# A change to a kernel

A Trainium2 kernel in raw Bass. Each change is traced through the code before it is run; then its result is given, and at the end why.

## The inputs

From the reference program:

~~~python
kernel_name = 'mk_cond_seq_d2_seqx_r8_93f5f1'
~~~

The reference program's inputs, by name, type and shape:

~~~text
x: float32 [32, 128, 128]
cond_2048: float32 [32, 256]
mask_BxS_ik0: int32 [32, 128]
mask_BxSx1_fk1: float32 [32, 128, 1]
L0_cond_norm_scale: float32 [128]
L0_cond_norm_bias: float32 [128]
L0_cond_Wq: float32 [128, 128]
L0_cond_bq: float32 [128]
L0_cond_Wk: float32 [128, 128]
L0_cond_bk: float32 [128]
L0_cond_Wv: float32 [128, 128]
L0_cond_bv: float32 [128]
L0_cond_film_emb_W: float32 [256, 256]
L0_cond_film_emb_b: float32 [256]
L0_cond_film_norm_scale: float32 [128]
L0_cond_film_norm_bias: float32 [128]
L0_cond_film_out_W: float32 [128, 128]
L0_cond_film_out_b: float32 [128]
L1_cond_ln_w: float32 [128]
L1_cond_ln_b: float32 [128]
L1_cond_Wq: float32 [128, 128]
L1_cond_bq: float32 [128]
L1_cond_Wk: float32 [128, 128]
L1_cond_bk: float32 [128]
L1_cond_Wv: float32 [128, 128]
L1_cond_bv: float32 [128]
L1_cond_W_emb: float32 [256, 256]
L1_cond_b_emb: float32 [256]
L1_cond_ln2_w: float32 [128]
L1_cond_ln2_b: float32 [128]
L1_cond_W_out: float32 [128, 128]
L1_cond_b_out: float32 [128]
~~~

## The kernel

This version passes the check below. Parts that the changes do not touch are left out, as marked.

~~~python
from contextlib import ExitStack
import concourse.bass as bass
from concourse import mybir
F32 = mybir.dt.float32
F16 = mybir.dt.float16
BF16 = mybir.dt.bfloat16
I32 = mybir.dt.int32
ALU = mybir.AluOpType
ACT = mybir.ActivationFunctionType
AX = mybir.AxisListType
NSEQ, T, D, E = 32, 128, 128, 256
HEADS = (16, 8)
G = 4
SPL = NSEQ // G
NSTEP = 2 * SPL
EPS = 1e-5
Q, K, V, O = range(4)
NV = 10
V_G1, V_B1, V_BS, V_BT, V_G2, V_B2 = range(4, NV)
def cond_attention(nc, x, cond, mask0, mask1, vectors, weights, emb_w, out):
    ctx = ExitStack()
    with ctx:
        def sb(name, shape, dt=F32):
            return ctx.enter_context(nc.sbuf_tensor(name, shape, dt))
        def two(name, shape, dt=F32):
            return [sb(f"{name}{p}", shape, dt) for p in (0, 1)]
        def sem(name):
            return ctx.enter_context(nc.semaphore(name))
        ident = sb("ident", [128, 128])
# ... lines 30 to 40 left out
        w_emb = sb("w_emb", [128, 2, 2, 256])
# ... lines 42 to 72 left out
        xs = sb("xs", [128, NSTEP * G, 128])
        x_now = two("x_now", [128, G, 128])
        x_sums = two("x_sums", [128, G, 6])
        x_stat = two("x_stat", [128, G, 2])
        x_adj = two("x_adj", [128, 2, G])
# ... lines 78 to 82 left out
        q_nmax_t = two("q_nmax_t", [64, 128], F16)
        eq_t = two("eq_t", [128, 512])
# ... lines 85 to 88 left out
        ekn_t = two("ekn_t", [128, 512])
        ek = two("ek", [128, 512])
        v_sb = two("v_sb", [128, 512])
        attn = [two(f"attn{l}_", [128, G, 128 + HEADS[l]]) for l in (0, 1)]
        q_rsum = two("q_rsum", [128, G, 16])
        y_sb = two("y_sb", [128, 512])
        y_sums = two("y_sums", [128, G, 6])
        y_stat = two("y_stat", [128, G, 2])
        y_adj = two("y_adj", [128, 2, G])
        y_rstd = two("y_rstd", [128, G])
        yn = two("yn", [128, G, 128])
        u_t = two("u_t", [128, 512])
        tanh_t = two("tanh_t", [128, 512])
        h_t = two("h_t", [128, 512])
        bank = [ctx.enter_context(nc.psum_tensor(f"bank{b}", [128, 512], F32)) for b in range(8)]
        b_xt, b_q, b_k, b_v, b_kv, b_y0, b_y1, b_out = bank
        b_y = (b_y0, b_y1)
        x_copied = [sem(f"x_copied{i}") for i in (0, 1)]
        x_in = [sem(f"x_in{i}") for i in range(4)]
        x_now_in = [sem(f"x_now_in{i}") for i in (0, 1)]
        w_in = [sem(f"w_in{l}") for l in (0, 1)]
        vec_in, emb_in, cond_in, mask_in, brow_in, mrow_in = (
            sem(n) for n in ("vec_in", "emb_in", "cond_in", "mask_in", "brow_in", "mrow_in"))
        setup = ("ones ident shapes0 shapes1 pool_link mask_parts mask_ones ones16 "
                 "cond_half cols cond_tanh cond_silu cond_cols film valid0 valid_cols dve_link "
                 "cols_ps valid_ps cond_ps film_ps")
        R = {n: sem("r_" + n) for n in setup.split()}
        RL = {n: [sem(f"r_{n}{l}") for l in (0, 1)]
              for n in "w_gain w_hi w_lo shift bias_ps bias_hi biases".split()}
        names = ("xsums xstat xadj xrstd xnorm xt xh xl qm qmax qmaxt qmaxT qc eq k kmax kexp krsum ekn ekt ek "
                 "v vs kv at y qrsum ynorm ysums ystat yadj yrstd z zt u th h out res dout")
        S = {n: sem("s_" + n) for n in names.split()}
        def wait(eng, name, value):
            if isinstance(value, int) and value <= 0:
                return
            eng.wait_ge(S[name], value)
        def wait_apart(eng, *pairs):
            on_register = [(name, eng.lower_val(value)) for name, value in pairs
                           if not isinstance(value, int)]
            for name, value in pairs:
                if isinstance(value, int):
                    wait(eng, name, value)
            if on_register:
                eng.wait_ge(R["ones"], 1)
            for name, value in on_register:
                eng.wait_ge(S[name], value)
        def bodies(eng, body, extra):
            def single(t, extra=None):
                body(t, t // 2, t % 2, *[(s // SPL if 0 <= s < NSTEP else None) for s in (t + 1, t, t - 1, t - 2, t - 3)],
                     extra=extra or (lambda point: None))
            def loop(first, end, layer):
                with eng.Fori(0, (end - first) // 2) as pair:
                    for j in (0, 1):
                        body(pair * 2 + (first + j), pair + first // 2, j, *[layer] * 5)
            single(0, extra)
            for t in range(1, 4):
                single(t)
            loop(4, SPL, 0)
            for t in range(SPL, NSTEP + 3):
                single(t)
        def cols(t, n):
            return bass.ds(t * n, n)
        def one(i):
            return slice(i * 128, (i + 1) * 128)
        def flat(ap):
            return ap.rearrange("p b d -> p (b d)")
        def by_seq(ap):
            return ap.rearrange("p (b d) -> p b d", b=G)
        block = ctx.enter_context(nc.Block())
        @block.sync
        def _(sp):
            def load_x(dst, g, n, s):
                sp.dma_start(dst, x[g * G:(g + n) * G].rearrange("b t d -> t b d")).then_inc(s, 16)
            load_x(x_now[0][:, :, :], 0, 1, x_now_in[0])
            sp.dma_start(w_raw[:, 0], weights[:, 0]).then_inc(w_in[0], 16)
            sp.dma_start(bias_row[0:1], vectors[:, 0:4, :].rearrange("l v d -> l (v d)").unsqueeze(0)
                         ).then_inc(brow_in, 16)
            load_x(x_now[1][:, :, :], 1, 1, x_now_in[1])
            sp.dma_start(cond_sb[:, :], cond).then_inc(cond_in, 16)
            sp.wait_ge(R["mask_ones"], 1)
            for j in (0, 1):
                sp.dma_start(mask_rows[j:j + 1, :], ones_rows[:, j, :]).then_inc(mrow_in, 16)
            sp.wait_ge(R["mask_parts"], 1)
            for l in (0, 1):
                for j in (0, 1):
                    sp.dma_start(mask_rows[2 + j:3 + j, l * NSEQ * T:(l + 1) * NSEQ * T], mparts[:, 2 * l + j, :]
                                 ).then_inc(mrow_in, 16)
            sp.dma_start(w_raw[:, 1], weights[:, 1]).then_inc(w_in[1], 16)
            load_x(xs[:, 2 * G:3 * G, :], 2, 1, x_in[2])
            sp.dma_start(w_emb[:, :, :, :], emb_w).then_inc(emb_in, 16)
            for i in (0, 1):
                load_x(xs[:, i * G:(i + 1) * G, :], i, 1, x_in[i])
            load_x(xs[:, 3 * G:NSEQ, :], 3, SPL - 3, x_in[3])
            def copy(s, p, *written):
                wait_apart(sp, ("xsums", s - 1), ("xnorm", s - 1), *written)
                sp.dma_start(x_now[p][:, :, :], xs[:, cols(s, G), :]).then_inc(x_copied[p], 16)
            for i in (2, 3):
                sp.wait_ge(x_in[i], 16)
                copy(i, i % 2)
            with sp.Fori(0, SPL // 2 - 2) as pair:
                for j in (0, 1):
                    copy(pair * 2 + (4 + j), j)
            with sp.Fori(0, SPL // 2) as pair:
                for j in (0, 1):
                    copy(pair * 2 + (SPL + j), j, ("res", pair * 2 + (1 + j)))
            with sp.Fori(0, SPL // 2) as pair:
                for j in (0, 1):
                    wait_apart(sp, ("res", pair * 2 + (SPL + 1 + j)))
                    sp.dma_start(out[bass.ds((pair * 2 + j) * G, G)].rearrange("b t d -> t b d"),
                                 xs[:, cols(pair * 2 + (SPL + j), G), :]).then_inc(S["dout"], 16)
            sp.wait_ge(S["dout"], 16 * SPL)
        @block.gpsimd
        def _(pool):
            made = [0]
            def step(ins):
                made[0] += 1
                ins.then_inc(R["pool_link"], 1)
                pool.wait_ge(R["pool_link"], made[0])
            nc.gpsimd.memset(ones[:], 1.0).then_inc(R["ones"], 1)
            pool.wait_ge(R["ones"], 1)
            nc.gpsimd.memset(neg_half[:], -0.5)
            step(nc.gpsimd.affine_select(out=ident[:], in_=ones[:, 0:128], pattern=[[-1, 128]], base=0,
                                         channel_multiplier=1, compare_op=ALU.is_equal, fill=0.0))
            nc.gpsimd.tensor_copy(ident16[:], ident[:]).then_inc(R["ident"], 1)
            def shapes(l):
                h, dh = HEADS[l], 128 // HEADS[l]
                step(nc.gpsimd.affine_select(out=head_of[l][:], in_=ones[:, 0:h], pattern=[[-dh, h]], base=0,
                                             channel_multiplier=1, compare_op=ALU.is_ge, fill=0.0))
                step(nc.gpsimd.affine_select(out=head_of[l][:], in_=head_of[l][:], pattern=[[dh, h]], base=dh - 1,
                                             channel_multiplier=-1, compare_op=ALU.is_ge, fill=0.0))
                step(nc.gpsimd.affine_select(out=spread[l][:], in_=ones[0:G * h, :], pattern=[[1, 512]], base=0,
                                             channel_multiplier=-dh, compare_op=ALU.is_ge, fill=0.0))
                step(nc.gpsimd.affine_select(out=spread[l][:], in_=spread[l][:], pattern=[[-1, 512]], base=dh - 1,
                                             channel_multiplier=dh, compare_op=ALU.is_ge, fill=0.0))
                step(nc.gpsimd.tensor_copy(same_head[l][:, :].rearrange("c (h e) -> c h e", h=h),
                                           head_of[l][:, :].unsqueeze(2).broadcast_to([128, h, dh])))
                step(nc.gpsimd.tensor_copy(attn[l][0][:, :, 128:128 + h],
                                           head_of[l][:, :].unsqueeze(1).broadcast_to([128, G, h])))
                nc.gpsimd.tensor_copy(attn[l][1][:, :, 128:128 + h],
                                      head_of[l][:, :].unsqueeze(1).broadcast_to([128, G, h])
                                      ).then_inc(R[f"shapes{l}"], 1)
            def rstd(name, adj, rstd_, s):
                wait(pool, name + "adj", s + 1)
                nc.gpsimd.tensor_tensor(rstd_[:, :], adj[:, 1, :], neg_half[:, :], ALU.pow).then_inc(
                    S[name + "rstd"], 1)
            def norm(name, src, adj, rstd_, dst, s, done, *free):
                wait_apart(pool, (name + "rstd", s + 1), *free)
                for i in range(G):
                    last = nc.gpsimd.tensor_scalar(dst[:, i, :], src[:, i, :], adj[:, 0, i:i + 1], rstd_[:, i:i + 1],
                                                   ALU.add, ALU.mult)
                last.then_inc(S[done], 1)
            rstd("x", x_adj[0], x_rstd[0], 0)
            norm("x", x_now[0], x_adj[0], x_rstd[0], xn[0], 0, "xnorm")
            shapes(0)
            def body(t, m, p, n, a, b, c, d, extra=lambda point: None):
                q = 1 - p
                if n is not None:
                    rstd("x", x_adj[q], x_rstd[q], t + 1)
                    norm("x", x_now[q], x_adj[q], x_rstd[q], xn[q], t + 1, "xnorm", ("xt", t))
                if c is not None:
                    rstd("y", y_adj[p], y_rstd[p], t - 2)
                    norm("y", by_seq(y_sb[p][:, :]), y_adj[p], y_rstd[p], yn[p], t - 2, "z",
                         ("zt", t - 3))
                if a is not None:
                    wait_apart(pool, ("krsum", t + 1), ("ekt", t - 1))
                    for i in range(G):
                        last = nc.gpsimd.tensor_scalar(ekn_t[p][:, one(i)], ek_t[p][:, one(i)],
                                                       k_rsum[p][:, i:i + 1], 1.0, ALU.mult, ALU.mult)
                    last.then_inc(S["ekn"], 1)
                extra(0)
            bodies(pool, body, lambda point: shapes(1))
        @block.vector
        def _(dve):
            made = [0]
            def step(ins):
                made[0] += 1
                ins.then_inc(R["dve_link"], 1)
                dve.wait_ge(R["dve_link"], made[0])
            def sums_of(name, src, sums, which=range(G)):
                for i in which:
                    last = nc.vector.bn_stats(sums[:, i, :], src(i))
                if i == G - 1:
                    last.then_inc(S[name + "sums"], 1)
            def stats_of(name, sums, stat, s):
                wait_apart(dve, (name + "sums", s + 1))
                for i in range(G):
                    last = nc.vector.bn_aggr(stat[:, i, :], sums[:, i, :])
                last.then_inc(S[name + "stat"], 1)
            def vec(l, v):
                return vec_cols[:, l * NV + v:l * NV + v + 1]
            def weights_of(l):
                dve.wait_ge(R["ones"], 1)
                dve.wait_ge(w_in[l], 16)
                nc.vector.tensor_scalar(w_gain[:, l], w_raw[:, l, 0:3], vec(l, V_G1), 1.0, ALU.mult,
                                        ALU.mult).then_inc(RL["w_gain"][l], 1)
                nc.vector.tensor_scalar(shift_rep[:, l, :], ones[:, 0:4], vec(l, V_B1), 1.0, ALU.mult,
                                        ALU.mult).then_inc(RL["shift"][l], 1)
            def low_parts(l):
                dve.wait_ge(RL["w_hi"][l], 1)
                nc.vector.tensor_tensor(w_lo[:, l], w_gain[:, l], w_hi[:, l], ALU.subtract).then_inc(RL["w_lo"][l], 1)
            def biases_of(l, ps, ps_bq):
                dve.wait_ge(RL["bias_ps"][l], 1)
                step(nc.vector.tensor_copy(bias_hi[:, l], ps[0:4, :]))
                step(nc.vector.tensor_scalar(bias_part[:, l], bias_hi[:, l], plus_minus[:, 0:1], 1.0, ALU.mult,
                                             ALU.mult))
                step(nc.vector.scalar_tensor_tensor(out=bias2[:, l].rearrange("r n d -> r (n d)"), in0=ps[0:4, :],
                                                    scalar=ident[0:4, 1:2], in1=bias_part[:, l], op0=ALU.mult,
                                                    op1=ALU.add))
                nc.vector.tensor_scalar(k_rows[:, l], bias2[:, l, K], ones_34[:, 0:1], 1.0, ALU.add, ALU.mult)
                nc.vector.tensor_tensor(bq_col[:, l:l + 1], ps_bq, vec(l, Q), ALU.add).then_inc(RL["biases"][l], 1)
# ... lines 299 to 301 left out
            dve.wait_ge(R["cols_ps"], 1)
            nc.vector.tensor_copy(vec_cols[:, :], b_xt[:, 0:2 * NV]).then_inc(R["cols"], 1)
            dve.wait_ge(R["cols"], 1)
            weights_of(0)
            def first_stats(s):
                dve.wait_ge(x_now_in[s], 16)
                sums_of("x", lambda i: x_now[s][:, i, :], x_sums[s])
                stats_of("x", x_sums[s], x_stat[s], s)
# ... lines 310 to 313 left out
            step(nc.vector.tensor_scalar(valid_raw[:, :], mask0_i[:, :], 1, 1.0, ALU.not_equal, ALU.mult))
            nc.vector.tensor_scalar(mparts[:, 2, :], mterm1[:, :], -999424.0, 1.0, ALU.mult, ALU.mult)
            nc.vector.tensor_scalar(mparts[:, 3, :], mterm1[:, :], -576.0, 1.0, ALU.mult,
                                    ALU.mult).then_inc(R["mask_parts"], 1)
            step(nc.vector.tensor_reduce(n_valid[:, 0:1], valid_raw[:, :], AX.X, ALU.add))
            low_parts(0)
            step(nc.vector.reciprocal(n_valid[:, 1:2], n_valid[:, 0:1]))
            step(nc.vector.tensor_scalar(n_valid[:, 2:3], n_valid[:, 1:2], 0.0, 1.0, ALU.mult, ALU.mult))
            nc.vector.tensor_scalar(valid0[:, :], valid_raw[:, :], n_valid[:, 2:3], None, ALU.add
                                    ).then_inc(R["valid0"], 1)
            dve.wait_ge(R["ident"], 1)
            nc.vector.tensor_tensor(ones_34[:, :], ident[0:4, 2:3], ident[0:4, 3:4], ALU.add)
            step(nc.vector.tensor_tensor(plus_minus[:, :], ident[0:4, 0:1], ident[0:4, 1:2], ALU.subtract))
            biases_of(0, b_q, b_v[:, 0:1])
            first_stats(1)
            def extra_setup(point):
                if point == 0:
                    dve.wait_ge(R["valid_ps"], 1)
                    nc.vector.tensor_copy(valid[:, :], b_kv[:, 0:2 * NSEQ]).then_inc(R["valid_cols"], 1)
                    dve.wait_ge(cond_in, 16)
                    nc.vector.tensor_scalar(cond_half[:, :], cond_sb[:, :], 0.5, 1.0, ALU.mult, ALU.mult
                                            ).then_inc(R["cond_half"], 1)
                    weights_of(1)
                elif point == 1:
                    dve.wait_ge(R["cond_tanh"], 1)
                    nc.vector.scalar_tensor_tensor(out=cond_silu[:, :], in0=cond_tanh[:, :], scalar=1.0,
                                                   in1=cond_half[:, :], op0=ALU.add, op1=ALU.mult
                                                   ).then_inc(R["cond_silu"], 1)
                    low_parts(1)
                    dve.wait_ge(R["cond_ps"], 1)
                    nc.vector.tensor_copy(cond_t[:, :, :], b_out[:, 0:64].rearrange("c (k b) -> c k b", k=2)
                                          ).then_inc(R["cond_cols"], 1)
                else:
                    biases_of(1, b_kv, b_y1[:, 0:1])
                    film_columns()
            def film_columns():
                dve.wait_ge(R["film_ps"], 1)
                for l in (0, 1):
                    film = slice(l * NSEQ, (l + 1) * NSEQ)
                    sc, sh = b_y0[:, l * 64:l * 64 + 32], b_y0[:, l * 64 + 32:l * 64 + 64]
                    step(nc.vector.tensor_scalar(film_1s[:, film], sc, vec(l, V_BS), 1.0, ALU.add, ALU.add))
                    nc.vector.tensor_scalar(film_a[:, film], film_1s[:, film], vec(l, V_G2), 0.5, ALU.mult, ALU.mult)
                    step(nc.vector.tensor_scalar(film_2s[:, film], film_1s[:, film], vec(l, V_B2), 1.0,
                                                 ALU.mult, ALU.mult))
                    step(nc.vector.scalar_tensor_tensor(out=film_3s[:, film], in0=sh, scalar=vec(l, V_BT),
                                                        in1=film_2s[:, film], op0=ALU.add, op1=ALU.add))
                    last = nc.vector.tensor_scalar(film_b[:, film], film_3s[:, film], 0.5, 1.0, ALU.mult, ALU.mult)
                last.then_inc(R["film"], 1)
            def body(t, m, p, n, a, b, c, d, extra=lambda point: None):
                q = 1 - p
                later = not isinstance(t, int) or t + 2 < NSTEP
                def later_sums(*which):
                    if later:
                        sums_of("x", lambda i: x_now[p][:, i, :], x_sums[p], which)
                if later:
                    dve.wait_ge(x_copied[p], (m + 1) * 16)
                later_sums(0, 1)
                if a is not None:
                    wait(dve, "xh", t + 1)
                    wait(dve, "qc", t - 1)
                    nc.vector.tensor_tensor(xl_t[p][:, :], b_xt[:, :], xh_t[p][:, :], ALU.subtract
                                            ).then_inc(S["xl"], 1)
                extra(0)
                if b is not None:
                    wait(dve, "kv", t)
                    wait(dve, "y", t - 2)
                    nc.vector.tensor_tensor(attn[b][q][:, :, 0:128], by_seq(b_kv[:, :]),
                                            same_head[b][:, :].unsqueeze(1).broadcast_to([128, G, 128]),
                                            ALU.mult).then_inc(S["at"], 1)
                later_sums(2)
                if a is not None:
                    h = HEADS[a]
                    wait(dve, "k", t + 1)
                    wait(dve, "kexp", t - 1)
                    nc.vector.tensor_reduce(k_nmax[p][:, :], by_seq(b_k[:, :]), AX.X, ALU.max, negate=True
                                            ).then_inc(S["kmax"], 1)
                    wait(dve, "qm", t + 1)
                    nc.vector.tensor_reduce(q_nmax[p][:, 0:G * h], b_q[:, :].rearrange("t (g e) -> t g e", g=G * h),
                                            AX.X, ALU.max, negate=True).then_inc(S["qmax"], 1)
                if d is not None:
                    wait(dve, "th", t - 2)
                    wait(dve, "out", t - 3)
                    nc.vector.scalar_tensor_tensor(out=h_t[q][:, :], in0=tanh_t[q][:, :], scalar=1.0,
                                                   in1=u_t[q][:, :], op0=ALU.add, op1=ALU.mult).then_inc(S["h"], 1)
                later_sums(3)
                if a is not None:
                    wait(dve, "qmaxt", t + 1)
                    nc.vector.tensor_copy(q_nmax_t[p][0:G * h, :], b_q[0:G * h, 0:64].bitcast(F16)
                                          ).then_inc(S["qmaxT"], 1)
                extra(1)
                if b is not None:
                    hb = HEADS[b]
                    wait(dve, "y", t)
                    for e in (0, 1):
                        last = nc.vector.reciprocal(
                            q_rsum[q][:, 2 * e:2 * e + 2, 0:hb],
                            b_y[e][:, 0:2 * (128 + hb)].rearrange("t (b e) -> t b e", b=2)[:, :, 128:128 + hb])
                    last.then_inc(S["qrsum"], 1)
                if a is not None:
                    wait(dve, "kexp", t + 1)
                    wait(dve, "ekn", t - 1)
                    nc.vector.reciprocal(k_rsum[p][:, :], k_sum[p][:, :]).then_inc(S["krsum"], 1)
                if b is not None:
                    wait(dve, "qrsum", t)
                    wait(dve, "z", t - 2)
                    for e in (0, 1):
                        last = nc.vector.tensor_tensor(
                            y_sb[q][:, 256 * e:256 * e + 256].rearrange("t (b h e) -> t b h e", b=2, h=hb),
                            b_y[e][:, 0:2 * (128 + hb)].rearrange("t (b e) -> t b e", b=2)[:, :, 0:128]
                            .rearrange("t b (h e) -> t b h e", h=hb),
                            q_rsum[q][:, 2 * e:2 * e + 2, 0:hb].unsqueeze(3).broadcast_to([128, 2, hb, 128 // hb]),
                            ALU.mult)
                    last.then_inc(S["ynorm"], 1)
                if later:
                    wait(dve, "xadj", t + 1)
                    stats_of("x", x_sums[p], x_stat[p], t + 2)
                if b is not None:
                    wait(dve, "ynorm", t)
                    wait(dve, "yadj", t - 2)
                    sums_of("y", lambda i: y_sb[q][:, one(i)], y_sums[q])
                    stats_of("y", y_sums[q], y_stat[q], t - 1)
                extra(2)
                if d is not None:
                    wait(dve, "out", t - 2)
                    if isinstance(t, int) and t in (3, 4, 5):
                        dve.wait_ge(x_in[t - 3], 16)
                    nc.vector.tensor_tensor(flat(xs[:, cols(t + (SPL - 3 if d == 0 else -3), G), :]), b_out[:, :],
                                            flat(xs[:, cols(t - 3, G), :]), ALU.add).then_inc(S["res"], 1)
            bodies(dve, body, extra_setup)
        @block.scalar
        def _(act):
            act.dma_start(vec_rows[:, :], vectors.rearrange("l v d -> (l v) d")).then_inc(vec_in, 16)
            act.dma_start(mask0_i[:, :], mask0).then_inc(mask_in, 16)
            act.dma_start(mask1_f[:, :], mask1.rearrange("b t one -> b (t one)")).then_inc(mask_in, 16)
            def adjust(name, stat, adj, s):
                wait(act, name + "stat", s + 1)
                nc.scalar.activation(adj[:, 1, :], stat[:, :, 1], ACT.Copy, bias=EPS)
                nc.scalar.activation(adj[:, 0, :], stat[:, :, 0], ACT.Copy, scale=-1.0).then_inc(S[name + "adj"], 1)
            def high_parts(l):
                act.wait_ge(RL["w_gain"][l], 1)
                nc.scalar.copy(w_hi[:, l], w_gain[:, l]).then_inc(RL["w_hi"][l], 1)
            high_parts(0)
            for s in (0, 1):
                adjust("x", x_stat[s], x_adj[s], s)
            def extra_setup(point):
                if point == 0:
                    act.wait_ge(R["cond_half"], 1)
                    nc.scalar.activation(cond_tanh[:, :], cond_half[:, :], ACT.Tanh).then_inc(R["cond_tanh"], 1)
                    high_parts(1)
                elif point == 1:
                    act.wait_ge(R["valid_cols"], 1)
                else:
                    act.wait_ge(RL["biases"][1], 1)
                    act.wait_ge(R["film"], 1)
            def body(t, m, p, n, a, b, c, d, extra=lambda point: None):
                q = 1 - p
                if b is not None:
                    wait(act, "ekt", t)
                    wait(act, "kv", t - 2)
                    nc.scalar.copy(ek[q][:, :], b_k[:, :]).then_inc(S["ek"], 1)
                if a is not None:
                    wait(act, "xt", t + 1)
                    wait(act, "qc", t - 1)
                    nc.scalar.copy(xh_t[p][:, :], b_xt[:, :]).then_inc(S["xh"], 1)
                if c is not None:
                    adjust("y", y_stat[p], y_adj[p], t - 2)
                extra(0)
                if b is not None:
                    wait(act, "qc", t)
                    wait(act, "y", t - 2)
                    nc.scalar.activation(eq_t[q][:, :], b_q[:, :], ACT.Exp, bias=bq_col[:, b:b + 1]
                                         ).then_inc(S["eq"], 1)
                if d is not None:
                    wait(act, "u", t - 2)
                    nc.scalar.activation(tanh_t[q][:, :], u_t[q][:, :], ACT.Tanh).then_inc(S["th"], 1)
                if a is not None:
                    wait(act, "kmax", t + 1)
                    wait(act, "ekn", t - 1)
                    for i in range(G):
                        last = nc.scalar.activation(ek_t[p][:, one(i)], b_k[:, one(i)],
                                                    ACT.Exp, bias=k_nmax[p][:, i:i + 1],
                                                    accum_out=k_sum[p][:, i:i + 1])
                    last.then_inc(S["kexp"], 1)
                extra(1)
                if a is not None:
                    wait(act, "v", t + 1)
                    wait(act, "kv", t - 1)
                    for i in range(G):
                        last = nc.scalar.activation(v_sb[p][:, one(i)], b_v[:, one(i)],
                                                    ACT.Copy, scale=valid[:, bass.ds(t * G + i, 1)])
                    last.then_inc(S["vs"], 1)
                if c is not None:
                    wait(act, "zt", t - 1)
                    wait(act, "h", t - 3)
                    for i in range(G):
                        col = (t - 2) * G + i
                        last = nc.scalar.activation(u_t[p][:, one(i)], b_xt[:, one(i)],
                                                    ACT.Identity, bias=film_b[:, bass.ds(col, 1)],
                                                    scale=film_a[:, bass.ds(col, 1)])
                    last.then_inc(S["u"], 1)
                if not isinstance(t, int) or t + 2 < NSTEP:
                    adjust("x", x_stat[p], x_adj[p], t + 2)
                extra(2)
            bodies(act, body, extra_setup)
        @block.tensor
        def _(pe):
            mm = nc.tensor.matmul
            def bias_products(l, ps, ps_bq):
                pe.wait_ge(brow_in, 16)
                pe.wait_ge(w_in[l], 16)
                pe.wait_ge(RL["shift"][l], 1)
                mm(ps[0:4, :], ones[0:1, 0:4], bias_row[0:1, l], start=True, stop=False)
                mm(ps[0:4, 0:384], shift_rep[:, l, :], w_raw[:, l, 0:3].rearrange("c n d -> c (n d)"),
                   start=False, stop=True)
                mm(ps_bq, w_raw[:, l, Q], shift_rep[:, l, 0:1], start=True, stop=True).then_inc(RL["bias_ps"][l], 1)
            pe.wait_ge(R["ident"], 1)
            pe.wait_ge(vec_in, 16)
            nc.tensor.transpose(b_xt[:, 0:2 * NV], vec_rows[:, :], ident[0:2 * NV, 0:2 * NV]).then_inc(R["cols_ps"], 1)
            bias_products(0, b_q, b_v[:, 0:1])
            pe.wait_ge(R["cols"], 1)
            def extra_setup(point):
                if point == 0:
                    pe.wait_ge(R["valid0"], 1)
                    nc.tensor.transpose(b_kv[:, 0:32], valid0[:, :], ident[0:32, 0:32])
                    nc.tensor.transpose(b_kv[:, 32:64], mask1_f[:, :], ident[0:32, 0:32]).then_inc(R["valid_ps"], 1)
                    pe.wait_ge(RL["biases"][0], 1)
                    pe.wait_ge(RL["w_lo"][0], 1)
                    pe.wait_ge(R["ones16"], 1)
                    pe.wait_ge(mrow_in, 96)
                elif point == 1:
                    pe.wait_ge(R["shapes0"], 1)
                    pe.wait_ge(R["valid_cols"], 1)
                    bias_products(1, b_kv, b_y1[:, 0:1])
                else:
                    pe.wait_ge(R["cond_silu"], 1)
                    for k in (0, 1):
                        last = nc.tensor.transpose(b_out[:, 32 * k:32 + 32 * k], cond_silu[:, 128 * k:128 * k + 128],
                                                   ident[0:32, 0:32])
                    last.then_inc(R["cond_ps"], 1)
                    pe.wait_ge(R["cond_cols"], 1)
                    pe.wait_ge(emb_in, 16)
                    for l in (0, 1):
                        for part in (0, 1):
                            o = l * 64 + part * 32
                            for k in (0, 1):
                                last = mm(b_y0[:, o:o + 32], w_emb[:, l, k, part * 128:part * 128 + 128],
                                          cond_t[:, k, :], start=(k == 0), stop=(k == 1))
                    last.then_inc(R["film_ps"], 1)
                    pe.wait_ge(R["film"], 1)
                    pe.wait_ge(RL["biases"][1], 1)
                    pe.wait_ge(RL["w_lo"][1], 1)
                    pe.wait_ge(R["shapes1"], 1)
            def add_bias(ps, l, n, stop=False):
                mm(by_seq(ps[:, :]), ones16[:, :], bias2[0:2, l, n].unsqueeze(1).broadcast_to([2, G, 128]),
                   start=True, stop=stop)
            def body(t, m, p, n, a, b, c, d, extra=lambda point: None):
                q = 1 - p
                if b is not None:
                    wait(pe, "ekn", t)
                    wait(pe, "kexp", t)
                    for i in range(G):
                        last = nc.tensor.transpose(b_k[:, one(i)], ekn_t[q][:, one(i)], ident[:, :])
                    last.then_inc(S["ekt"], 1)
                if a is not None:
                    wait(pe, "xnorm", t + 1)
                    wait(pe, "u", t - 2)
                    for i in range(G):
                        last = nc.tensor.transpose(b_xt[:, one(i)], xn[p][:, i, :], ident[:, :])
                    last.then_inc(S["xt"], 1)
                if b is not None:
                    wait(pe, "ek", t)
                    wait(pe, "vs", t)
                    wait(pe, "at", t - 1)
                    for i in range(G):
                        l, r = (v_sb[q], ek[q]) if b == 0 else (ek[q], v_sb[q])
                        last = mm(b_kv[:, one(i)], l[:, one(i)], r[:, one(i)], start=True, stop=True)
                    last.then_inc(S["kv"], 1)
                if a is not None:
                    h = HEADS[a]
# ... lines 593 to 599 left out
                    wait(pe, "xl", t + 1)
                    mm(b_k[:, :], wh[:, K], xl_t[p][:, :], start=False, stop=True).then_inc(S["k"], 1)
                    wait(pe, "eq", t)
                    add_bias(b_q, a, Q)
                    for i in range(G):
                        last = mm(b_q[:, one(i)], xh_t[p][:, one(i)], wh[:, Q], start=False, stop=(i == G - 1))
                    last.then_inc(S["qm"], 1)
                if b is not None:
                    w = 128 + HEADS[b]
                    wait(pe, "at", t)
                    wait(pe, "eq", t)
                    wait(pe, "ynorm", t - 1)
                    for i in range(G):
                        o = (i % 2) * w
                        last = mm(b_y[i // 2][:, o:o + w], eq_t[q][:, one(i)], attn[b][q][:, i, :],
                                  start=True, stop=True)
                    last.then_inc(S["y"], 1)
                if a is not None:
                    wait_apart(pe, ("qmax", t + 1))
                    nc.tensor.transpose(b_q[0:G * h, 0:64].bitcast(F16), q_nmax[p][:, 0:G * h], ident16[:, :]
                                        ).then_inc(S["qmaxt"], 1)
                    wait(pe, "vs", t)
                    add_bias(b_v, a, V)
                    for i in range(G):
                        mm(b_v[:, one(i)], xh_t[p][:, one(i)], wh[:, V], start=False, stop=False)
                        mm(b_v[:, one(i)], xh_t[p][:, one(i)], wl[:, V], start=False, stop=False)
                        last = mm(b_v[:, one(i)], xl_t[p][:, one(i)], wh[:, V], start=False, stop=(i == G - 1))
                    last.then_inc(S["v"], 1)
                if c is not None:
# ... lines 629 to 633 left out
                if a is not None:
                    extra(1)
                    wait(pe, "qmaxT", t + 1)
                    mm(b_q[:, :], wh[:, Q], xh_t[p][:, :], start=True, stop=False)
                    mm(b_q[:, :], wl[:, Q], xh_t[p][:, :], start=False, stop=False)
                    mm(b_q[:, :], wh[:, Q], xl_t[p][:, :], start=False, stop=False)
                    for i in range(G):
                        last = mm(b_q[:, one(i)], spread[a][:, one(i)], q_nmax_t[p][0:G * h, :], start=False,
                                  stop=(i == G - 1))
                    last.then_inc(S["qc"], 1)
                extra(2)
                if d is not None:
                    wait(pe, "h", t - 2)
                    wait(pe, "res", t - 3)
                    add_bias(b_out, d, O)
                    for i in range(G):
                        last = mm(b_out[:, one(i)], h_t[q][:, one(i)], w_raw[:, d, O], start=False, stop=(i == G - 1))
                    last.then_inc(S["out"], 1)
            bodies(pe, body, extra_setup)
_VECTORS = [["bq", "bk", "bv", "film_out_b", "norm_scale", "norm_bias", "film_emb_b", "film_norm_scale",
             "film_norm_bias"],
            ["bq", "bk", "bv", "b_out", "ln_w", "ln_b", "b_emb", "ln2_w", "ln2_b"]]
_WEIGHTS = [["Wq", "Wk", "Wv", "film_out_W"], ["Wq", "Wk", "Wv", "W_out"]]
_EMB = ["film_emb_W", "W_emb"]
def kernel(**inputs):
# ... lines 659 to 661 left out
    def of(l, name):
        return _np.asarray(inputs[f"L{l}_cond_{name}"])
# ... lines 664 to 674 left out
    for name, value in given.items():
        a = _np.ascontiguousarray(value)
        arrays[f"in_{name}_dram"] = a
        aps[name] = nc.dram_tensor(f"in_{name}_dram", a.shape, mybir.dt.from_np(a.dtype), kind="ExternalInput").ap()
    out = nc.dram_tensor("out_0_dram", (NSEQ, T, D), F32, kind="ExternalOutput").ap()
# ... lines 680 to 684 left out
~~~

## The check

Each version is built for the chip and then run in the instruction-level simulator with its race detector on. The run must end, and the outputs must be finite and agree with the reference within bounds. A version can fail by a data race, a semaphore race, a deadlock, NaN or inf, wrong values, a read of memory that it has not written, or a refusal by the build. The simulator fills memory that was never written with NaN and refuses most reads of bytes that still belong to an earlier tile. The race detector takes semaphore waits and drains, with what follows from them, as order. Queue order serves between TensorE's matmuls and transposes, except in the row-tile case below; on another engine it does not order a compute instruction's write after an earlier compute instruction's read, whatever the distance. It also counts as data races, when nothing orders them, two engines on one PSUM bank and 32-partition quadrant, reads included; two matmuls from different row tiles of one tiling mode into one bank and quadrant; and two Pool instructions in which different Q7 cores both read or both write the same 16 partitions, the cores being counted from each operand's start partition. A wait on an engine's compute instruction covers its earlier compute instructions. Most reads of SBUF or PSUM bytes last written under another tensor's name are refused, padding included.

## Change 1, to the kernel above

~~~diff
--- before.py
+++ after.py
@@ -100,11 +100,11 @@
         u_t = two("u_t", [128, 512])
         tanh_t = two("tanh_t", [128, 512])
         h_t = two("h_t", [128, 512])
-        bank = [ctx.enter_context(nc.psum_tensor(f"bank{b}", [128, 512], F32)) for b in range(8)]
-        b_xt, b_q, b_k, b_v, b_kv, b_y0, b_y1, b_out = bank
-        b_y = (b_y0, b_y1)
+        b_xt, b_q, b_k, b_v, b_kv, b_out = (
+            ctx.enter_context(nc.psum_tensor("b_" + n, [128, 512], F32)) for n in ("xt", "q", "k", "v", "kv", "out"))
+        b_y = ctx.enter_context(nc.psum_tensor("b_y", [128, G, 256], F32))
         x_copied = [sem(f"x_copied{i}") for i in (0, 1)]
-        x_in = [sem(f"x_in{i}") for i in range(4)]
+        x_in = [sem(f"x_in{i}") for i in (0, 1)]
         x_now_in = [sem(f"x_now_in{i}") for i in (0, 1)]
         w_in = [sem(f"w_in{l}") for l in (0, 1)]
         vec_in, emb_in, cond_in, mask_in, brow_in, mrow_in = (
@@ -157,13 +157,15 @@
         block = ctx.enter_context(nc.Block())
         @block.sync
         def _(sp):
-            def load_x(dst, g, n, s):
-                sp.dma_start(dst, x[g * G:(g + n) * G].rearrange("b t d -> t b d")).then_inc(s, 16)
-            load_x(x_now[0][:, :, :], 0, 1, x_now_in[0])
+            def group(array, g):
+                return array[cols(g, G)].rearrange("b t d -> t b d")
+            def for_residual(g, p):
+                sp.dma_start(xs[:, cols(g, G), :], group(x, g)).then_inc(x_in[p], 16)
+            sp.dma_start(x_now[0][:, :, :], group(x, 0)).then_inc(x_now_in[0], 16)
             sp.dma_start(w_raw[:, 0], weights[:, 0]).then_inc(w_in[0], 16)
             sp.dma_start(bias_row[0:1], vectors[:, 0:4, :].rearrange("l v d -> l (v d)").unsqueeze(0)
                          ).then_inc(brow_in, 16)
-            load_x(x_now[1][:, :, :], 1, 1, x_now_in[1])
+            sp.dma_start(x_now[1][:, :, :], group(x, 1)).then_inc(x_now_in[1], 16)
             sp.dma_start(cond_sb[:, :], cond).then_inc(cond_in, 16)
             sp.wait_ge(R["mask_ones"], 1)
             for j in (0, 1):
@@ -174,28 +176,25 @@
                     sp.dma_start(mask_rows[2 + j:3 + j, l * NSEQ * T:(l + 1) * NSEQ * T], mparts[:, 2 * l + j, :]
                                  ).then_inc(mrow_in, 16)
             sp.dma_start(w_raw[:, 1], weights[:, 1]).then_inc(w_in[1], 16)
-            load_x(xs[:, 2 * G:3 * G, :], 2, 1, x_in[2])
             sp.dma_start(w_emb[:, :, :, :], emb_w).then_inc(emb_in, 16)
-            for i in (0, 1):
-                load_x(xs[:, i * G:(i + 1) * G, :], i, 1, x_in[i])
-            load_x(xs[:, 3 * G:NSEQ, :], 3, SPL - 3, x_in[3])
-            def copy(s, p, *written):
+            def next_input(s, p, src, *written):
                 wait_apart(sp, ("xsums", s - 1), ("xnorm", s - 1), *written)
-                sp.dma_start(x_now[p][:, :, :], xs[:, cols(s, G), :]).then_inc(x_copied[p], 16)
-            for i in (2, 3):
-                sp.wait_ge(x_in[i], 16)
-                copy(i, i % 2)
-            with sp.Fori(0, SPL // 2 - 2) as pair:
+                sp.dma_start(x_now[p][:, :, :], src).then_inc(x_copied[p], 16)
+            with sp.Fori(0, SPL // 2 - 1) as pair:
                 for j in (0, 1):
-                    copy(pair * 2 + (4 + j), j)
+                    s = pair * 2 + (2 + j)
+                    next_input(s, j, group(x, s))
+                    for_residual(s - 2, j)
+            for g in (SPL - 2, SPL - 1):
+                for_residual(g, g % 2)
             with sp.Fori(0, SPL // 2) as pair:
                 for j in (0, 1):
-                    copy(pair * 2 + (SPL + j), j, ("res", pair * 2 + (1 + j)))
+                    s = pair * 2 + (SPL + j)
+                    next_input(s, j, xs[:, cols(s, G), :], ("res", pair * 2 + (1 + j)))
             with sp.Fori(0, SPL // 2) as pair:
                 for j in (0, 1):
                     wait_apart(sp, ("res", pair * 2 + (SPL + 1 + j)))
-                    sp.dma_start(out[bass.ds((pair * 2 + j) * G, G)].rearrange("b t d -> t b d"),
-                                 xs[:, cols(pair * 2 + (SPL + j), G), :]).then_inc(S["dout"], 16)
+                    sp.dma_start(group(out, pair * 2 + j), xs[:, cols(pair * 2 + (SPL + j), G), :]).then_inc(S["dout"], 16)
             sp.wait_ge(S["dout"], 16 * SPL)
         @block.gpsimd
         def _(pool):
@@ -325,9 +324,9 @@
             nc.vector.tensor_tensor(ones_34[:, :], ident[0:4, 2:3], ident[0:4, 3:4], ALU.add)
             step(nc.vector.tensor_tensor(plus_minus[:, :], ident[0:4, 0:1], ident[0:4, 1:2], ALU.subtract))
             biases_of(0, b_q, b_v[:, 0:1])
-            first_stats(1)
             def extra_setup(point):
                 if point == 0:
+                    first_stats(1)
                     dve.wait_ge(R["valid_ps"], 1)
                     nc.vector.tensor_copy(valid[:, :], b_kv[:, 0:2 * NSEQ]).then_inc(R["valid_cols"], 1)
                     dve.wait_ge(cond_in, 16)
@@ -344,13 +343,13 @@
                     nc.vector.tensor_copy(cond_t[:, :, :], b_out[:, 0:64].rearrange("c (k b) -> c k b", k=2)
                                           ).then_inc(R["cond_cols"], 1)
                 else:
-                    biases_of(1, b_kv, b_y1[:, 0:1])
+                    biases_of(1, b_kv, b_y[:, 2, 0:1])
                     film_columns()
             def film_columns():
                 dve.wait_ge(R["film_ps"], 1)
                 for l in (0, 1):
                     film = slice(l * NSEQ, (l + 1) * NSEQ)
-                    sc, sh = b_y0[:, l * 64:l * 64 + 32], b_y0[:, l * 64 + 32:l * 64 + 64]
+                    sc, sh = b_y[:, 0, l * 64:l * 64 + 32], b_y[:, 0, l * 64 + 32:l * 64 + 64]
                     step(nc.vector.tensor_scalar(film_1s[:, film], sc, vec(l, V_BS), 1.0, ALU.add, ALU.add))
                     nc.vector.tensor_scalar(film_a[:, film], film_1s[:, film], vec(l, V_G2), 0.5, ALU.mult, ALU.mult)
                     step(nc.vector.tensor_scalar(film_2s[:, film], film_1s[:, film], vec(l, V_B2), 1.0,
@@ -365,9 +364,10 @@
                 def later_sums(*which):
                     if later:
                         sums_of("x", lambda i: x_now[p][:, i, :], x_sums[p], which)
-                if later:
+                if later and b is not None:
                     dve.wait_ge(x_copied[p], (m + 1) * 16)
-                later_sums(0, 1)
+                if b is not None:
+                    later_sums(0, 1)
                 if a is not None:
                     wait(dve, "xh", t + 1)
                     wait(dve, "qc", t - 1)
@@ -380,7 +380,8 @@
                     nc.vector.tensor_tensor(attn[b][q][:, :, 0:128], by_seq(b_kv[:, :]),
                                             same_head[b][:, :].unsqueeze(1).broadcast_to([128, G, 128]),
                                             ALU.mult).then_inc(S["at"], 1)
-                later_sums(2)
+                if b is not None:
+                    later_sums(2)
                 if a is not None:
                     h = HEADS[a]
                     wait(dve, "k", t + 1)
@@ -395,20 +396,13 @@
                     wait(dve, "out", t - 3)
                     nc.vector.scalar_tensor_tensor(out=h_t[q][:, :], in0=tanh_t[q][:, :], scalar=1.0,
                                                    in1=u_t[q][:, :], op0=ALU.add, op1=ALU.mult).then_inc(S["h"], 1)
-                later_sums(3)
-                if a is not None:
-                    wait(dve, "qmaxt", t + 1)
-                    nc.vector.tensor_copy(q_nmax_t[p][0:G * h, :], b_q[0:G * h, 0:64].bitcast(F16)
-                                          ).then_inc(S["qmaxT"], 1)
+                if b is not None:
+                    later_sums(3)
                 extra(1)
                 if b is not None:
                     hb = HEADS[b]
                     wait(dve, "y", t)
-                    for e in (0, 1):
-                        last = nc.vector.reciprocal(
-                            q_rsum[q][:, 2 * e:2 * e + 2, 0:hb],
-                            b_y[e][:, 0:2 * (128 + hb)].rearrange("t (b e) -> t b e", b=2)[:, :, 128:128 + hb])
-                    last.then_inc(S["qrsum"], 1)
+                    nc.vector.reciprocal(q_rsum[q][:, :, 0:hb], b_y[:, :, 128:128 + hb]).then_inc(S["qrsum"], 1)
                 if a is not None:
                     wait(dve, "kexp", t + 1)
                     wait(dve, "ekn", t - 1)
@@ -416,14 +410,14 @@
                 if b is not None:
                     wait(dve, "qrsum", t)
                     wait(dve, "z", t - 2)
-                    for e in (0, 1):
-                        last = nc.vector.tensor_tensor(
-                            y_sb[q][:, 256 * e:256 * e + 256].rearrange("t (b h e) -> t b h e", b=2, h=hb),
-                            b_y[e][:, 0:2 * (128 + hb)].rearrange("t (b e) -> t b e", b=2)[:, :, 0:128]
-                            .rearrange("t b (h e) -> t b h e", h=hb),
-                            q_rsum[q][:, 2 * e:2 * e + 2, 0:hb].unsqueeze(3).broadcast_to([128, 2, hb, 128 // hb]),
-                            ALU.mult)
-                    last.then_inc(S["ynorm"], 1)
+                    nc.vector.tensor_tensor(
+                        y_sb[q][:, :].rearrange("t (b h e) -> t b h e", b=G, h=hb),
+                        b_y[:, :, 0:128].rearrange("t b (h e) -> t b h e", h=hb),
+                        q_rsum[q][:, :, 0:hb].unsqueeze(3).broadcast_to([128, G, hb, 128 // hb]),
+                        ALU.mult).then_inc(S["ynorm"], 1)
+                if later and b is None:
+                    dve.wait_ge(x_copied[p], (m + 1) * 16)
+                    later_sums(*range(G))
                 if later:
                     wait(dve, "xadj", t + 1)
                     stats_of("x", x_sums[p], x_stat[p], t + 2)
@@ -435,8 +429,8 @@
                 extra(2)
                 if d is not None:
                     wait(dve, "out", t - 2)
-                    if isinstance(t, int) and t in (3, 4, 5):
-                        dve.wait_ge(x_in[t - 3], 16)
+                    if d == 0:
+                        dve.wait_ge(x_in[q], (m - 1 + p) * 16)
                     nc.vector.tensor_tensor(flat(xs[:, cols(t + (SPL - 3 if d == 0 else -3), G), :]), b_out[:, :],
                                             flat(xs[:, cols(t - 3, G), :]), ALU.add).then_inc(S["res"], 1)
             bodies(dve, body, extra_setup)
@@ -453,10 +447,10 @@
                 act.wait_ge(RL["w_gain"][l], 1)
                 nc.scalar.copy(w_hi[:, l], w_gain[:, l]).then_inc(RL["w_hi"][l], 1)
             high_parts(0)
-            for s in (0, 1):
-                adjust("x", x_stat[s], x_adj[s], s)
+            adjust("x", x_stat[0], x_adj[0], 0)
             def extra_setup(point):
                 if point == 0:
+                    adjust("x", x_stat[1], x_adj[1], 1)
                     act.wait_ge(R["cond_half"], 1)
                     nc.scalar.activation(cond_tanh[:, :], cond_half[:, :], ACT.Tanh).then_inc(R["cond_tanh"], 1)
                     high_parts(1)
@@ -494,6 +488,9 @@
                                                     ACT.Exp, bias=k_nmax[p][:, i:i + 1],
                                                     accum_out=k_sum[p][:, i:i + 1])
                     last.then_inc(S["kexp"], 1)
+                    h = HEADS[a]
+                    wait(act, "qmaxt", t + 1)
+                    nc.scalar.copy(q_nmax_t[p][0:G * h, :], b_q[0:G * h, 0:64].bitcast(F16)).then_inc(S["qmaxT"], 1)
                 extra(1)
                 if a is not None:
                     wait(act, "v", t + 1)
@@ -543,7 +540,7 @@
                 elif point == 1:
                     pe.wait_ge(R["shapes0"], 1)
                     pe.wait_ge(R["valid_cols"], 1)
-                    bias_products(1, b_kv, b_y1[:, 0:1])
+                    bias_products(1, b_kv, b_y[:, 2, 0:1])
                 else:
                     pe.wait_ge(R["cond_silu"], 1)
                     for k in (0, 1):
@@ -556,7 +553,7 @@
                         for part in (0, 1):
                             o = l * 64 + part * 32
                             for k in (0, 1):
-                                last = mm(b_y0[:, o:o + 32], w_emb[:, l, k, part * 128:part * 128 + 128],
+                                last = mm(b_y[:, 0, o:o + 32], w_emb[:, l, k, part * 128:part * 128 + 128],
                                           cond_t[:, k, :], start=(k == 0), stop=(k == 1))
                     last.then_inc(R["film_ps"], 1)
                     pe.wait_ge(R["film"], 1)
@@ -568,12 +565,6 @@
                    start=True, stop=stop)
             def body(t, m, p, n, a, b, c, d, extra=lambda point: None):
                 q = 1 - p
-                if b is not None:
-                    wait(pe, "ekn", t)
-                    wait(pe, "kexp", t)
-                    for i in range(G):
-                        last = nc.tensor.transpose(b_k[:, one(i)], ekn_t[q][:, one(i)], ident[:, :])
-                    last.then_inc(S["ekt"], 1)
                 if a is not None:
                     wait(pe, "xnorm", t + 1)
                     wait(pe, "u", t - 2)
@@ -610,8 +601,7 @@
                     wait(pe, "eq", t)
                     wait(pe, "ynorm", t - 1)
                     for i in range(G):
-                        o = (i % 2) * w
-                        last = mm(b_y[i // 2][:, o:o + w], eq_t[q][:, one(i)], attn[b][q][:, i, :],
+                        last = mm(b_y[:, i, 0:w], eq_t[q][:, one(i)], attn[b][q][:, i, :],
                                   start=True, stop=True)
                     last.then_inc(S["y"], 1)
                 if a is not None:
@@ -642,6 +632,12 @@
                                   stop=(i == G - 1))
                     last.then_inc(S["qc"], 1)
                 extra(2)
+                if a is not None:
+                    wait(pe, "ekn", t + 1)
+                    wait(pe, "kexp", t + 1)
+                    for i in range(G):
+                        last = nc.tensor.transpose(b_k[:, one(i)], ekn_t[p][:, one(i)], ident[:, :])
+                    last.then_inc(S["ekt"], 1)
                 if d is not None:
                     wait(pe, "h", t - 2)
                     wait(pe, "res", t - 3)
~~~

### Trace

1. Inventory, in diff order.
 - PSUM: six one-bank tensors plus `b_y` [128, 4, 256] F32. `x_in` goes from four semaphores to two.
 - sp: the inputs of groups 2-7 go from DRAM straight to `x_now`. `for_residual` loads `xs` group by group, incrementing `x_in[g%2]`. The output loop uses `group` too.
 - DVE setup: `first_stats(1)` moves into point 0. The bias and film reads use `b_y[:, 2, 0:1]` and `b_y[:, 0, ...]`.
 - DVE body: at t = 0 the x sums come late. The `q_nmax_t` copy and its `qmaxt` wait are removed. The reciprocal and y multiply become single instructions. The residual waits on `x_in[q]`.
 - ACT: `adjust` of group 1 moves to point 0. ACT now makes `q_nmax_t`.
 - PE: bias and film outputs go to `b_y`. The `ekn` transposes move from the start of body t+1 to the end of body t. The y matmuls write `b_y[:, i, 0:w]`.

2. PSUM size and legality. `b_y` is 4*256*4 = 4096 bytes, two banks; six more make eight. Output i starts at i*1024 bytes and is 144 or 136 floats wide, so i = 0,1 sit in one bank and i = 2,3 in the next, with none crossing. Each matmul is a complete product, so a `start=True` in the shared bank destroys no pending sum. The DVE multiply has one PSUM tensor input, an SBUF scale and three free dims, as before. The Trainium skill allows one instruction to read several PSUM banks. Nothing is refused here.

3. Setup use of `b_y`. Index 2 is byte 2048, the second bank, where layer 1's bq column goes. The film products lie in index 0, columns 0-127. DVE waits `bias_ps` and `film_ps`, and PE waits `film` and `biases[1]` before leaving point 2. The first y matmul is in body 1, so these accesses are ordered.

4. Does moving `ekt` create a cycle? In body 0, PE reaches `wait(pe, "ekn", 1)` after point 2. Pool's `ekn` needs `krsum` 1; DVE gives it after point 1, which needs `cond_ps` from PE's point 2, already issued. PE's point 2 needs `shapes1`, which Pool makes after `ekn` 1, and that waits for DVE's `krsum` 1. DVE's `film` follows krsum and the group 2 sums. Those need `x_copied[0]`, which sp issues after xsums 1 and xnorm 1. The group 2 stats also wait `xadj` 1, done early. At t = 5, `ekn` 6 needs `krsum` 6; DVE reaches it with y 5, kexp 6 and th 3, none behind PE's `ekt` 6. `yadj` 4 comes early in ACT's body. At t = 15 PE issues the last `ekt`, 16, and ACT copies it in body 16. No cycle appears.

5. Are b_k accesses still ordered? The transposes wait `kexp` and `ekn` t+1, and DVE's kmax read precedes kexp. ACT's `ek` copy waits `ekt`, and PE waits `ek` in the kv block before the next K products. Part of the block after it is left out, but the kv block's printed wait precedes the gap. Closed.

6. `q_nmax_t` on ACT. It reads fp16 from PSUM into SBUF, which is legal for ScalarE. The read waits `qmaxt`, and PE's next b_q write waits `qmaxT`. Reuse of slot p two bodies later follows ACT's `wait(act, "qc", t)`. The removed DVE wait on `qmaxt` also protected `q_nmax[p]`; before rewriting it DVE waits `qm` t+1, a PE matmul later than the old transpose. Covered.

7. The moved x statistics. `x_sums[0]` is rewritten for group 2 in body 0 after `x_copied[0]`. sp issued that copy after xnorm 1, which depends on xstat 1, so the earlier aggregation is finished. Group 3 hangs on xnorm 2 in the same way. ACT's `adjust` of group 1 precedes Pool's need without a loop back: DVE's `first_stats(1)` waits `x_now_in[1]` and stands behind the wait for `xh` 1, which follows `xt` 1 and `xnorm` 1. b is None with later true only at t = 0.

8. Counts on `x_in`. sp's loop has three pairs: s = 2..7 and residual groups 0..5, then groups 6 and 7. DVE at t = 3 (m=1, p=1, q=0) waits `x_in[0]` at 16 for group 0; at t = 4 `x_in[1]` at 16 for group 1; at t = 5 `x_in[0]` at 32 for group 2; at t = 10 (m=5, p=0) `x_in[1]` at 64 for group 7. Every total matches the number of DMAs needed.

9. Can the increments of two DMAs meet one wait? Group 0's load on `x_in[0]` is issued at s = 2 and group 2's at s = 4. Between them sp waits `("xsums", s - 1), ("xnorm", s - 1)`, that is 2 and 2, then 3 and 3. xsums 3 is reached in DVE's body 0 and xnorm 3 in Pool's body 1. Both depend on `x_now` and `x_copied`; neither reads `xs` or waits `x_in`. DVE's first `x_in[0]` wait is in body 3. sp itself never waits `x_in`, so group 0 and group 2 can be in flight together.

10. Does the queue close that? The Trainium skill's DMA page says completion is not FIFO per issuing engine, and that with two DMAs in flight on one semaphore a wait for the lower multiple of 16 can pass on the later DMA's increments before the first has landed. So `x_in[0] >= 16` at t = 3, taken by itself, can be met by a mix of increments for groups 0 and 2, while `flat(xs[:, cols(t - 3, G), :])` reads group 0. Taken by itself, the wait on `x_in[1]` does the same with groups 1 and 3. The last pair is issued in the same way: group 7 without group 5's completion being observed.

11. Compare `x_copied[p]`. Issuing group s waits xsums s-1, so group s-2 was summed, and DVE had waited for its copy. One increment of 16 is in flight there, so it is sound. `dout` and `mrow_in` are waited only at their totals. `x_in` alone has intermediate waits over unordered increments.

12. Remaining data hazards. `xs` groups 8-15 are written by DVE and read by sp after `res`. The residual loads write groups 0-7 once, and `x_now` overwrites keep the xsums and xnorm waits. Nothing else fails in the printed lines. The semaphore fault exists on every schedule because no chain orders the increments with the wait. Its consequence would be a read of an unlanded group 0. The forecast is a semaphore race on `x_in`.

Verdict before the run: it fails with a semaphore race (chance of passing: 17 in 100).

### Result

The version passed the check.

## Why change 1 passed

A near version deadlocked:

~~~text
DeadlockException: Deadlock detected!
simulate(): machine quiescent with 5 timeline(s) still parked — deadlock:
  The program has branches, so an instruction said to be still to come may never run.
  Core 0: DVE is stuck at I-1379 (EventSemaphore, just before kernel.py:434): x_copied1 (Sem101) is 112 and must be >= 144. Everything found on this core that adds to it has run; SP I-172 (DMACopy, kernel.py:182) is the last in program order.
  Core 0: ACT is stuck at I-3184 (EventSemaphore, just after kernel.py:482): barrier_Pool_Activation_PE_DVE_SP_release (Sem97) is 0 and must be >= 1. PL I-3193 (EventSemaphore) would add 4, but comes 1 instruction after I-3192, where PL is stuck.
[cut]
~~~

From that version to this one:

~~~diff
--- before.py
+++ after.py
@@ -416,5 +416,5 @@
                         q_rsum[q][:, :, 0:hb].unsqueeze(3).broadcast_to([128, G, hb, 128 // hb]),
                         ALU.mult).then_inc(S["ynorm"], 1)
-                if b is None:
+                if later and b is None:
                     dve.wait_ge(x_copied[p], (m + 1) * 16)
                     later_sums(*range(G))
~~~

The line most easily got wrong is the guard `if later and b is None:`. By the code, `b` is None at t = 0 and again at t = 17 and 18, where t-1 is no longer below `NSTEP` = 16, while `later` holds only for t + 2 < 16. So the guard leaves t = 0 alone.

The near version had `if b is None:`. At t = 17 (m = 8, p = 1) it waits `x_copied[1]` for (8+1)*16 = 144. sp issues the odd copies s = 3, 5, 7, 9, 11, 13 and 15: seven, or 112. The message prints exactly "is 112 and must be >= 144", with DVE parked there and ACT waiting at the barrier; the rest of the message is cut. By the code, PE waits in body 18 for `h` 16, and sp waits for `res`, both of which DVE would have to give.

The two `x_in` semaphores are the other risk. Their totals fit the waits, 16 up to 64, and the detector reported nothing. No printed wait orders group 0's load before group 2's. That the checker accepts this because DVE has by then waited `x_copied` for DMAs that sp issues on the same queue behind both loads is likely, not shown.

The Trainium skill's DMA page says two DMAs in flight on one semaphore can let the lower wait pass early. The pass does not settle that for the chip (not run there).

The trace in hindsight. Step 12 went wrong as a forecast of the checker; step 10 looked at the `x_in` wait by itself and left out DVE's earlier `x_copied` waits. Step 12 held that "The semaphore fault exists on every schedule because no chain orders the increments with the wait". It turned the skill's warning about the chip into a certain report by the detector, although the printed rules do not say how the detector treats increments of DMAs issued on one queue. At t = 3 DVE has already waited `x_copied[1]` for 32, the input of group 5, which sp issues behind the residual loads of groups 0 and 2; by the DMA page each engine's increment lands after that engine's earlier writes, so group 0 has landed by then.

The missing semaphore chain in step 9 recounts correctly, and so do the `x_in` values in step 8.

Step 7 did reach the riskiest guard, with "b is None with later true only at t = 0". It never tested t = 17 against the seven odd copies, 112 against 144, which is what makes `later` necessary. Steps 2 to 6 stand: the `b_y` banks, the moved `ekt` and `qmaxT` are closed by the lines they name.

To carry over. When a pipelined body gains a wait for the case where a stage index is None, evaluate that guard in the drain steps as well as at the start and compare the awaited count with the increments issued. Keep apart what the detector reports and what a skill page warns of on the chip when in-flight DMAs share a semaphore.
